# A change to a kernel

A Trainium2 kernel in Tile. Each change is traced through the code before it is run; then its result is given, and at the end why.

## The inputs

From the reference program:

~~~python
kernel_name = 'mk_seq_postln_d1_jaxref_r8_310f0e'
~~~

The reference program's inputs, by name, type and shape:

~~~text
L0_attn_x: float32 [16, 512, 128]
L0_attn_Wq: float32 [128, 128]
L0_attn_Wk: float32 [128, 128]
L0_attn_Wv: float32 [128, 128]
L0_attn_Wo: float32 [128, 128]
L0_attn_G1: float32 [128, 8]
L0_attn_G2: float32 [8, 128]
L0_attn_gamma: float32 [128]
L0_attn_beta: float32 [128]
L0_attn_theta: float32 [16, 1, 8]
L0_ffn_router_w: float32 [8, 128]
L0_ffn_rg: float32 [8, 128, 512]
L0_ffn_ru: float32 [8, 128, 512]
L0_ffn_rd: float32 [8, 512, 128]
L0_ffn_sg: float32 [128, 1024]
L0_ffn_su: float32 [128, 1024]
L0_ffn_sd: float32 [1024, 128]
~~~

## The kernel

This version passes the check below.

~~~python
import math
from contextlib import ExitStack
import concourse.bass as bass
import concourse.tile as tile
from concourse import mybir
from concourse.bass import ds, ts
from concourse.masks import make_identity
from concourse._compat import with_exitstack
F32 = mybir.dt.float32
I32 = mybir.dt.int32
AF = mybir.ActivationFunctionType
ALU = mybir.AluOpType
AX = mybir.AxisListType
PSUM = bass.MemoryType.PSUM
DRAM = bass.MemoryType.DRAM
ORDERED = {mybir.EngineType.PE, mybir.EngineType.Activation, mybir.EngineType.DVE, mybir.EngineType.Pool}
P = 128
B, N, D = 16, 512, 128
NC = N // P
T = B * N
NT = T // P
E, CAP, IR, IS = 8, 1280, 512, 1024
NS = CAP // P
NSLOT = E * CAP
LN_EPS = 1e-5
RMS_EPS = 2.0 ** -23
FLT_MIN = 2.0 ** -126
C1 = 6.28125
C2 = 2029.0 / 2 ** 20
C3 = 2.0 * math.pi - C1 - C2
MAGIC = 1.5 * 2.0 ** 23
PI_BELOW = 3.141592
@with_exitstack
def tile_kernel(
    ctx: ExitStack,
    tc: tile.TileContext,
    x: bass.AP,
    xt: bass.AP,
    wqkv: bass.AP,
    wo: bass.AP,
    g1t: bass.AP,
    g2: bass.AP,
    gamma: bass.AP,
    beta: bass.AP,
    theta: bass.AP,
    router_t: bass.AP,
    rg: bass.AP,
    ru: bass.AP,
    rd: bass.AP,
    sg: bass.AP,
    su: bass.AP,
    sd: bass.AP,
    out: bass.AP,
):
    nc = tc.nc
    outv = out.rearrange("(t p) d -> p t d", p=P)
    keep = ctx.enter_context(tc.tile_pool(name="keep", bufs=1))
    dram = ctx.enter_context(tc.tile_pool(name="dram", bufs=1, space=DRAM))
    small = ctx.enter_context(tc.tile_pool(name="small", bufs=4))
    hp = ctx.enter_context(tc.tile_pool(name="hid", bufs=3))
    sp = ctx.enter_context(tc.tile_pool(name="sil", bufs=2))
    xg_dram = dram.tile([NSLOT, D], F32, name="xg_dram")
    y_dram = dram.tile([NSLOT + P, D], F32, name="y_dram")
    ident = keep.tile([P, P], F32, name="ident")
    make_identity(nc, ident)
    neghalf = keep.tile([P, NT], F32, name="neghalf")
    nc.gpsimd.memset(neghalf, -0.5)
    x1 = keep.tile([P, NT, D], F32, name="x1")
    x1T = keep.tile([P, T], F32, name="x1T")
    base = x1T.rearrange("p (t d) -> p t d", d=D)
    rms = keep.tile([P, NT], F32, name="rms")
    logits = keep.tile([P, NT, E], F32, name="logits")
    wts = keep.tile([P, 2, NT], F32, name="wts")
    idx = keep.tile([P, 2, NT], I32, name="idx")
    sg_sb = keep.tile([P, IS], F32, name="sg_sb")
    su_sb = keep.tile([P, IS], F32, name="su_sb")
    sd_sb = keep.tile([P, IS // P, D], F32, name="sd_sb")
    def ln_stats(src, mv, n):
        st = small.tile([P, n, 6], F32, tag="st", name="st")
        for c in range(n):
            nc.vector.bn_stats(st[:, c, :], src[:, c, :])
        for c in range(n):
            nc.vector.bn_aggr(mv[:, c, :], st[:, c, :])
    def rstd_of(var, n, eps):
        ve = small.tile([P, n], F32, tag="ve", name="ve")
        nc.vector.tensor_scalar(ve, var, eps, None, ALU.add)
        r = small.tile([P, n], F32, tag="rstd", name="rstd")
        nc.gpsimd.tensor_tensor(r, ve, neghalf[:, :n], ALU.pow)
        return r
    def shared_steps(b):
        h = {}
        up, down = [], []
        seq = x1T[:, ts(b, N)]
        half = IS // P // 2
        def gate_half(i):
            if i % half == 0:
                h[i // half] = hp.tile([P, half, N], F32, tag="h", name=f"h_{b}_{i}")
            pool, tag = home["g"]
            pg = pool.tile([P, N], F32, tag=tag, name=f"pg_{b}_{i}")
            nc.tensor.matmul(pg, sg_sb[:, ts(i, P)], seq, start=True, stop=True)
            sl = sp.tile([P, N], F32, tag="sl", name=f"sl_{b}_{i}")
            nc.scalar.activation(sl, pg, AF.Silu)
            h["s", i] = sl
        def up_half(i):
            pool, tag = home["u"]
            pu = pool.tile([P, N], F32, tag=tag, name=f"pu_{b}_{i}")
            nc.tensor.matmul(pu, su_sb[:, ts(i, P)], seq, start=True, stop=True)
            nc.vector.tensor_tensor(h[i // half][:, i % half, :], h.pop(("s", i)), pu, ALU.mult)
        def down_half(c, k):
            if k == 0:
                pool, tag = home["d"]
                h["d"] = pool.tile([P, D], F32, tag=tag, name=f"pd_{b}_{c}")
            pd = h["d"]
            for i in range(k * half, k * half + half):
                nc.tensor.matmul(
                    pd, h[k][:, i - k * half, ts(c, P)], sd_sb[:, i, :], start=(i == 0), stop=(i == IS // P - 1)
                )
            if k == 1:
                t = b * NC + c
                nc.vector.tensor_tensor(base[:, t, :], pd, x1[:, t, :], ALU.add)
                done.add(t)
        for i in range(IS // P):
            up.append((b, UP_NS, lambda i=i: gate_half(i)))
            up.append((b, UP_NS, lambda i=i: up_half(i)))
        for c in range(NC):
            for k in range(2):
                down.append((b, DOWN_NS, lambda c=c, k=k: down_half(c, k)))
        return up, down
    home = {}
    done = set()
    UP_NS, DOWN_NS = 860, 440
    def shared_order(seqs):
        steps, behind = [], []
        for b in seqs:
            up, down = shared_steps(b)
            steps += up[:4] + behind + up[4:]
            behind = down
        return steps + behind
    feed = shared_order(range(B))
    groups = [(0, 4), (4, 8), (8, 11), (11, 13), (13, 15), (15, 16)]
    with ExitStack() as ph:
        cst = ph.enter_context(tc.tile_pool(name="cst", bufs=1))
        wk1 = ph.enter_context(tc.tile_pool(name="wk1", bufs=1))
        wk2 = ph.enter_context(tc.tile_pool(name="wk2", bufs=2))
        wk3 = ph.enter_context(tc.tile_pool(name="wk3", bufs=3))
        xp = ph.enter_context(tc.tile_pool(name="xp", bufs=4))
        etp = ph.enter_context(tc.tile_pool(name="etp", bufs=8))
        rp = ph.enter_context(tc.tile_pool(name="route", bufs=1))
        ps_e = ph.enter_context(tc.tile_pool(name="ps_e", bufs=4, space=PSUM))
        ps_w = ph.enter_context(tc.tile_pool(name="ps_w", bufs=4, space=PSUM))
        home.update(g=(ps_w, "w"), u=(ps_w, "w"), d=(ps_w, "w"))
        xs, xts = {}, {}
        def load_xT(b):
            xts[b] = xT = wk2.tile([P, N], F32, tag="xT", name=f"xT_{b}")
            nc.sync.dma_start(xT, xt[b])
        def load_x(b):
            xs[b] = x_sb = xp.tile([P, NC, D], F32, tag="x_sb", name=f"x_{b}")
            nc.sync.dma_start(x_sb, x[b].rearrange("(c p) d -> p c d", p=P))
        with tc.manual_schedule(engines=ORDERED):
            th_sb = cst.tile([P, D], F32, name="th_sb")
            nc.sync.dma_start(th_sb, theta.partition_broadcast(P))
            W = cst.tile([P, 4, D], F32, name="W")
            nc.scalar.dma_start(W[:, 0:3, :], wqkv.rearrange("p (a d) -> p a d", d=D))
            load_xT(0)
            g1t_sb = cst.tile([8, D], F32, name="g1t_sb")
            nc.scalar.dma_start(g1t_sb, g1t)
            g2_sb = cst.tile([8, D], F32, name="g2_sb")
            nc.scalar.dma_start(g2_sb, g2)
            half_pi = cst.tile([P, 1], F32, name="half_pi")
            nc.vector.memset(half_pi, math.pi / 2)
            warm = cst.tile([P, 1], F32, name="warm")
            nc.scalar.activation(warm, half_pi, AF.Silu)
            load_x(0)
            wo_sb = cst.tile([P, D], F32, name="wo_sb")
            rw_sb = cst.tile([P, 32], F32, name="rw_sb")
            nc.gpsimd.memset(rw_sb, 0.0)
            gam = cst.tile([P, D], F32, name="gam")
            bet = cst.tile([P, D], F32, name="bet")
            load_xT(1)
            load_x(1)
            nc.sync.dma_start(wo_sb, wo)
            nc.sync.dma_start(rw_sb[:, 0:E], router_t)
            nc.sync.dma_start(gam, gamma.partition_broadcast(P))
            nc.sync.dma_start(bet, beta.partition_broadcast(P))
            posi = cst.tile([P, NC], I32, name="posi")
            nc.gpsimd.iota(posi, pattern=[[P, NC]], base=0, channel_multiplier=1)
            pos = cst.tile([P, NC], F32, name="pos")
            nc.vector.tensor_copy(pos, posi)
            rowi = cst.tile([P, 1], I32, name="rowi")
            nc.gpsimd.iota(rowi, pattern=[[0, 1]], base=0, channel_multiplier=1)
            nc.vector.tensor_scalar(rowi, rowi, 16, None, ALU.bitwise_and)
            bitf = cst.tile([P, 1], F32, name="bitf")
            nc.vector.tensor_copy(bitf, rowi)
            par = cst.tile([P, 2], F32, name="par")
            nc.vector.tensor_scalar(par[:, 0:1], bitf, -1.0 / 16, 1.0, ALU.mult, ALU.add)
            nc.vector.tensor_scalar(par[:, 1:2], bitf, 1.0 / 16, None, ALU.mult)
            expi = cst.tile([P, E], I32, name="expi")
            nc.gpsimd.iota(expi, pattern=[[1, E]], base=0, channel_multiplier=0)
            expf = cst.tile([P, E], F32, name="expf")
            nc.vector.tensor_copy(expf, expi)
            first = cst.tile([P, E], F32, name="first")
            nc.vector.tensor_scalar(first, expf, -1.0, float(E), ALU.mult, ALU.add)
            startrow = cst.tile([P, E], F32, name="startrow")
            nc.vector.tensor_scalar(startrow, expf, float(CAP), float(-NSLOT), ALU.mult, ALU.add)
            count = cst.tile([P, E], F32, name="count")
            nc.vector.memset(count, 0.0)
            ones = cst.tile([P, P], F32, name="ones")
            nc.vector.memset(ones, 1.0)
            causal = cst.tile([P, P], F32, name="causal")
            nc.gpsimd.affine_select(
                causal, ones, pattern=[[1, P]], compare_op=ALU.is_ge, fill=0.0, base=0, channel_multiplier=-1
            )
            tri = cst.tile([P, P], F32, name="tri")
            nc.gpsimd.affine_select(
                tri, ones, pattern=[[1, P]], compare_op=ALU.is_gt, fill=0.0, base=0, channel_multiplier=-1
            )
            bmask = cst.tile([P, 64], F32, name="bmask")
            nc.gpsimd.memset(bmask, 1.0)
            nc.gpsimd.affine_select(
                bmask, bmask, pattern=[[-16, 8], [0, 8]], compare_op=ALU.is_ge, fill=0.0, base=0, channel_multiplier=1
            )
            nc.gpsimd.affine_select(
                bmask, bmask, pattern=[[16, 8], [0, 8]], compare_op=ALU.is_ge, fill=0.0, base=15, channel_multiplier=-1
            )
            NVP = 4
            vpads = []
            for i in range(NVP):
                vp = cst.tile([P, 4, 4, 40], F32, name=f"vpad{i}")
                nc.gpsimd.memset(vp, 0.0)
                vpads.append(vp)
            zer = cst.tile([P, D], F32, name="zer")
            nc.vector.memset(zer, 0.0)
            nc.sync.dma_start(y_dram[ds(NSLOT, P), :], zer)
            pg = ps_w.tile([P, D], F32, tag="w", name="pg12")
            nc.tensor.matmul(pg, g1t_sb, g2_sb, start=True, stop=True)
            cst_tok = cst.tile([P, NC, 2, 16, 2, 8], F32, name="cst_tok")
            ang = wk1.tile([P, NC, D], F32, tag="o", name="ang")
            turns_ = wk1.tile([P, NC, D], F32, tag="w", name="turns")
            for c0, c1 in ((0, 1), (1, NC)):
                a, k = ang[:, c0:c1, :], turns_[:, c0:c1, :]
                for c in range(c0, c1):
                    nc.vector.tensor_scalar(ang[:, c, :], th_sb, pos[:, c : c + 1], None, ALU.mult)
                nc.vector.tensor_scalar(k, a, 1.0 / (2.0 * math.pi), MAGIC, ALU.mult, ALU.add)
                nc.vector.tensor_scalar(k, k, MAGIC, None, ALU.subtract)
                for part in (C1, C2, C3):
                    nc.vector.scalar_tensor_tensor(a, k, -part, a, ALU.mult, ALU.add)
                nc.vector.tensor_scalar(a, a, -PI_BELOW, PI_BELOW, ALU.max, ALU.min)
                nc.vector.scalar_tensor_tensor(k, a, -1.0, a, ALU.mult, ALU.max)
                for c in range(c0, c1):
                    for s, (from_, scale, bias) in enumerate([(turns_, -1.0, half_pi), (ang, 1.0, 0.0)]):
                        nc.scalar.activation(
                            cst_tok[:, c, 0, :, s, :], from_[:, c, :].rearrange("p (h d) -> p h d", d=8), AF.Sin,
                            scale=scale, bias=bias,
                        )
                if c0 == 0:
                    nc.vector.tensor_copy(W[:, 3, :], pg)
            for c0, c1 in ((0, 1), (1, NC)):
                nc.vector.tensor_copy(
                    cst_tok[:, c0:c1, 1].rearrange("p c h s d -> p c (h s d)"),
                    cst_tok[:, c0:c1, 0].rearrange("p c h s d -> p c (h s d)"),
                )
            nc.vector.tensor_scalar(wo_sb, wo_sb, 0.5, None, ALU.mult)
        hats, qkt, ets, states, gates, oTs = {}, {}, {}, {}, {}, {}
        def project(t):
            b, c = divmod(t, NC)
            pq = ps_w.tile([P, 4, D], F32, tag="w", name=f"pq_{t}")
            nc.tensor.matmul(
                pq.rearrange("p a d -> p (a d)"), xts[b][:, ts(c, P)], W.rearrange("p a d -> p (a d)"),
                start=True, stop=True,
            )
            qk = wk2.tile([P, 2 * D], F32, tag="qk", name=f"qk_{t}")
            nc.scalar.activation(qk, pq[:, 0:2, :].rearrange("p a d -> p (a d)"), AF.Silu)
            if c == 0:
                gates[b] = wk2.tile([P, NC, D], F32, tag="gate", name=f"gate_{b}")
            nc.scalar.activation(gates[b][:, c, :], pq[:, 3, :], AF.Tanh, scale=0.5)
            nc.scalar.copy(
                vpads[t % NVP][:, :, :, 0:8], pq[:, 2, :].rearrange("p (a b d) -> p a b d", a=4, b=4)
            )
            hats[t] = hat = wk2.tile([P, 2, 2 * D], F32, tag="hat", name=f"hat_{t}")
            nc.vector.tensor_tensor(
                hat.rearrange("p a (h s d) -> p (a h) s d", s=2, d=8),
                qk.rearrange("p (h d) -> p h d", d=8).unsqueeze(2).to_broadcast([P, 32, 2, 8]),
                cst_tok[:, c].rearrange("p a h s d -> p (a h) s d"),
                ALU.mult,
            )
        def turn_over(t):
            hat = hats[t]
            pt = ps_w.tile([P, 2, 2, P], F32, tag="w", name=f"pt_{t}")
            for a in range(2):
                for s in range(2):
                    nc.tensor.transpose(pt[:, a, s, :], hat[:, a, ts(s, P)], ident)
            kT = wk2.tile([P, 2, P], F32, tag="kT", name=f"kT_{t}")
            nc.scalar.copy(kT, pt[:, 1])
            q2 = wk2.tile([P, 2, 2, P], F32, tag="q2", name=f"q2_{t}")
            for j in range(2):
                nc.scalar.activation(q2[:, :, j, :], pt[:, 0], AF.Copy, scale=par[:, j : j + 1])
            qT = wk3.tile([P, 2, P], F32, tag="qT", name=f"qT_{t}")
            nc.scalar.copy(qT, pt[:, 0])
            qkt[t] = (kT, q2, qT)
        def remember(t):
            b, c = divmod(t, NC)
            hat = hats.pop(t)
            if c + 1 == NC:
                return
            vp = vpads[t % NVP]
            pst = ps_w.tile([P, 2, 64], F32, tag="w", name=f"pst_{t}")
            for s in range(2):
                for i in range(4):
                    nc.tensor.matmul(
                        pst[32 * i : 32 * i + 32, s, :], hat[:, 1, ds(s * P + 32 * i, 32)],
                        vp[:, 2 * s : 2 * s + 2, :, 0:8], start=True, stop=True,
                    )
            states[t] = new = wk3.tile([P, 2, 64], F32, tag="state", name=f"state_{t}")
            mask = bmask.unsqueeze(1).to_broadcast([P, 2, 64])
            if c == 0:
                nc.vector.tensor_tensor(new, pst, mask, ALU.mult)
            else:
                add = wk2.tile([P, 2, 64], F32, tag="add", name=f"add_{t}")
                nc.vector.tensor_tensor(add, pst, mask, ALU.mult)
                nc.gpsimd.tensor_tensor(new, states[t - 1], add, ALU.add)
        def energies(t):
            kT, q2, _ = qkt[t]
            pes = [ps_e.tile([P, 4, P], F32, tag="e", name=f"pe_{t}_{g}") for g in range(4)]
            for s in range(2):
                for g in range(4):
                    rows = slice(32 * g, 32 * g + 32)
                    nc.tensor.matmul(
                        pes[g][:, 2 * s : 2 * s + 2, :], kT[rows, s, :], q2[rows, s, :, :], start=True, stop=True
                    )
            ets[t] = []
            for g in range(4):
                et = etp.tile([P, 4, P], F32, tag="et", name=f"et_{t}_{g}")
                nc.vector.tensor_tensor(et, pes[g], causal.unsqueeze(1).to_broadcast([P, 4, P]), ALU.mult)
                ets[t].append(et)
        def values(t):
            b, c = divmod(t, NC)
            et, vpf = ets.pop(t), vpads[t % NVP].rearrange("p a b d -> p (a b d)")
            _, _, qT = qkt.pop(t)
            pout = ps_w.tile([P, P], F32, tag="w", name=f"pout_{t}")
            if c > 0:
                state = states.pop(t - 1) if c == NC - 1 else states[t - 1]
                for a in (0, 2, 1, 3):
                    s = a // 2
                    nc.tensor.matmul(
                        pout[32 * a : 32 * a + 32, :], state[:, s, ts(a % 2, 32)], qT[:, s, :],
                        start=True, stop=False,
                    )
            for gg in range(2):
                for j in range(2):
                    for a in (0, 2, 1, 3):
                        s, g = a // 2, 2 * (a % 2) + gg
                        at = a * 160 + 32 * (2 * gg + j)
                        nc.tensor.matmul(
                            pout[32 * a : 32 * a + 32, :], vpf[:, at : at + 32], et[g][:, 2 * s + j, :],
                            start=(c == 0 and gg == 0 and j == 0), stop=(gg == 1 and j == 1),
                        )
            if c == 0:
                oTs[b] = wk2.tile([P, N], F32, tag="oT", name=f"oT_{b}")
            nc.scalar.copy(oTs[b][:, ts(c, P)], pout)
        def after(b):
            mine = slice(b * NC, b * NC + NC)
            oT, gate, x_sb = oTs.pop(b), gates.pop(b), xs.pop(b)
            po = ps_w.tile([P, NC, D], F32, tag="w", name=f"po_{b}")
            for c in range(NC):
                nc.tensor.matmul(po[:, c, :], oT[:, ts(c, P)], wo_sb, start=True, stop=True)
            nc.gpsimd.tensor_tensor(x_sb, x_sb, bet.unsqueeze(1).to_broadcast([P, NC, D]), ALU.add)
            yield
            o = wk1.tile([P, NC, D], F32, tag="o", name=f"o_{b}")
            nc.vector.scalar_tensor_tensor(o, gate, 1.0, po, ALU.add, ALU.mult)
            yield
            mv = small.tile([P, NC, 2], F32, tag="mv", name="mv")
            ln_stats(o, mv, NC)
            r = rstd_of(mv[:, :, 1], NC, LN_EPS)
            yield
            w = wk1.tile([P, NC, D], F32, tag="w", name=f"w_{b}")
            for c in range(NC):
                nc.vector.scalar_tensor_tensor(
                    w[:, c, :], o[:, c, :], mv[:, c, 0:1], gam, ALU.subtract, ALU.mult
                )
            yield
            for c in range(NC):
                nc.vector.scalar_tensor_tensor(
                    w[:, c, :], w[:, c, :], r[:, c : c + 1], x_sb[:, c, :], ALU.mult, ALU.add
                )
            yield
            mv2 = small.tile([P, NC, 2], F32, tag="mv2", name="mv2")
            ln_stats(w, mv2, NC)
            r2 = rstd_of(mv2[:, :, 1], NC, LN_EPS)
            yield
            yield
            nb = small.tile([P, NC], F32, tag="nb", name="nb")
            nc.vector.scalar_tensor_tensor(nb, mv2[:, :, 0], -1.0, r2, ALU.mult, ALU.mult)
            for c in range(NC):
                nc.scalar.activation(
                    x1[:, b * NC + c, :], w[:, c, :], AF.Identity, bias=nb[:, c : c + 1], scale=r2[:, c : c + 1]
                )
            sq = small.tile([P, NC], F32, tag="sq", name="sq")
            nc.vector.tensor_tensor(sq, r2, r2, ALU.mult)
            nc.vector.tensor_tensor(sq, sq, mv2[:, :, 1], ALU.mult)
            nc.vector.tensor_scalar(sq, sq, RMS_EPS, None, ALU.add)
            nc.gpsimd.tensor_tensor(rms[:, mine], sq, neghalf[:, :NC], ALU.pow)
            yield
            px1 = ps_w.tile([P, N], F32, tag="w", name=f"px1_{b}")
            for c in range(NC):
                nc.tensor.transpose(px1[:, ts(c, P)], x1[:, b * NC + c, :], ident)
            nc.scalar.copy(x1T[:, ts(b, N)], px1)
            yield "narrow"
            plg = ps_w.tile([P, P], F32, tag="w", name=f"plg_{b}")
            for c in range(NC):
                nc.tensor.matmul(
                    plg[32 * c : 32 * c + 32, :], rw_sb, x1T[:, ds(b * N + c * P, P)], start=True, stop=True
                )
            lg = wk1.tile([P, P], F32, tag="lg", name=f"lg_{b}")
            nc.scalar.copy(lg, plg)
            yield
            plt = ps_w.tile([P, NC, 32], F32, tag="w", name=f"plt_{b}")
            nc.tensor.transpose(plt.rearrange("p c e -> p (c e)"), lg, ident)
            nc.vector.tensor_copy(logits[:, mine, :], plt[:, :, 0:E])
        def route(b0, b1):
            t0, n = b0 * NC, (b1 - b0) * NC
            mine = slice(t0, t0 + n)
            def wide(name):
                return rp.tile([P, n, E], F32, tag=name, name=f"{name}_{b0}")
            def narrow(name):
                return rp.tile([P, n], F32, tag=name, name=f"{name}_{b0}")
            def by_token(t):
                return t.unsqueeze(2).to_broadcast([P, n, E])
            def by_expert(t):
                return t.unsqueeze(1).to_broadcast([P, n, E])
            prob = wide("prob")
            nc.vector.tensor_tensor(prob, logits[:, mine, :], by_token(rms[:, mine]), ALU.mult)
            yield
            top = narrow("top")
            nc.vector.tensor_reduce(top, prob, AX.X, ALU.max)
            yield
            nc.vector.tensor_tensor(prob, prob, by_token(top), ALU.subtract)
            yield "exp"
            nc.scalar.activation(prob, prob, AF.Exp)
            yield "wait"
            tot = narrow("tot")
            nc.vector.tensor_reduce(tot, prob, AX.X, ALU.add)
            yield
            nc.vector.reciprocal(tot, tot)
            yield
            nc.vector.tensor_tensor(prob, prob, by_token(tot), ALU.mult)
            yield
            nc.vector.scalar_tensor_tensor(prob, prob, FLT_MIN, prob, ALU.is_ge, ALU.mult)
            yield
            hots, tops = [], []
            tmp = wide("tmp")
            for k in range(2):
                m = narrow(f"m{k}")
                nc.vector.tensor_reduce(m, prob, AX.X, ALU.max)
                yield
                nc.vector.tensor_tensor(tmp, prob, by_token(m), ALU.is_equal)
                yield
                nc.vector.tensor_tensor(tmp, tmp, by_expert(first), ALU.mult)
                yield
                f = narrow(f"f{k}")
                nc.vector.tensor_reduce(f, tmp, AX.X, ALU.max)
                yield
                hot = wide(f"hot{k}")
                nc.vector.tensor_tensor(hot, tmp, by_token(f), ALU.is_equal)
                yield
                if k == 0:
                    nc.vector.scalar_tensor_tensor(prob, hot, -4.0, prob, ALU.mult, ALU.add)
                    yield
                hots.append(hot)
                tops.append(m)
            sel = wide("sel")
            nc.vector.tensor_tensor(sel, hots[0], hots[1], ALU.add)
            yield "wait"
            self_ = sel.rearrange("p t e -> p (t e)")
            pin = ps_w.tile([P, 2, n, E], F32, tag="w", name=f"pin_{b0}")
            nc.tensor.matmul(pin[:, 0].rearrange("p t e -> p (t e)"), tri, self_, start=True, stop=True)
            nc.tensor.matmul(pin[:, 1].rearrange("p t e -> p (t e)"), ones, self_, start=True, stop=True)
            inside = rp.tile([P, 2, n, E], F32, tag="inside", name=f"inside_{b0}")
            nc.scalar.copy(inside, pin)
            both = narrow("both")
            nc.vector.tensor_tensor(both, tops[0], tops[1], ALU.add)
            yield
            nc.vector.reciprocal(both, both)
            yield
            for k in range(2):
                nc.vector.tensor_tensor(wts[:, k, mine], tops[k], both, ALU.mult)
                yield
            sums = [rp.tile([P, n + 1, E], F32, tag=f"sum{i}", name=f"sum{i}_{b0}") for i in range(2)]
            nc.vector.tensor_copy(sums[0][:, 0, :], count)
            yield
            nc.vector.tensor_copy(sums[0][:, 1:, :], inside[:, 1])
            yield
            step, a = 1, 0
            while step <= n:
                s0, s1 = sums[a], sums[1 - a]
                nc.vector.tensor_tensor(s1[:, step:, :], s0[:, step:, :], s0[:, : n + 1 - step, :], ALU.add)
                nc.vector.tensor_copy(s1[:, :step, :], s0[:, :step, :])
                yield
                step, a = 2 * step, 1 - a
            nc.vector.tensor_copy(count, sums[a][:, n, :])
            rank = sums[a][:, :n, :]
            nc.vector.tensor_tensor(rank, rank, inside[:, 0], ALU.add)
            yield
            nc.vector.tensor_scalar(tmp, rank, float(CAP), None, ALU.is_lt)
            yield
            nc.vector.tensor_tensor(rank, rank, by_expert(startrow), ALU.add)
            yield
            nc.vector.tensor_tensor(rank, rank, tmp, ALU.mult)
            yield
            for k in range(2):
                nc.vector.tensor_tensor(tmp, rank, hots[k], ALU.mult)
                yield
                f = narrow(f"slot{k}")
                nc.vector.tensor_reduce(f, tmp, AX.X, ALU.add)
                yield
                nc.vector.tensor_scalar(idx[:, k, mine], f, float(NSLOT), None, ALU.add)
                scatters.extend((k, t) for t in range(t0, t0 + n))
                yield
        def scatter(k, t):
            i = nc.gpsimd.indirect_dma_start(
                out=xg_dram[:, :],
                out_offset=bass.IndirectOffsetOnAxis(ap=idx[:, k, t : t + 1], axis=0),
                in_=x1[:, t, :],
                in_offset=None,
                bounds_check=NSLOT - 1,
                oob_is_err=False,
            )
            tc.declare_no_dep(i.ins, group="scatter", reason="rows of different slots")
            tc.add_to_no_dep_group("scatter", i.ins)
        scatters = []
        ready = {}
        turns, todo, told = [], [], {}
        def advance(gens, slot=None):
            for g in list(gens):
                if told.get(id(g)) == slot:
                    told[id(g)] = next(g, gens)
                    if told[id(g)] is gens:
                        gens.remove(g)
                        del told[id(g)]
        def shared(t, n=1):
            ns = 0
            for _ in range(n):
                if feed and ready.get(feed[0][0], 10 ** 9) <= t:
                    _, took, f = feed.pop(0)
                    f()
                    ns += took
            return ns
        def sprinkle(t, n, slot=None):
            for _ in range(n):
                if not todo or t < todo[0][0]:
                    return
                g = todo[0][1]
                if told.get(id(g)) not in (None, slot):
                    return
                r = told[id(g)] = next(g, todo)
                if r is todo:
                    todo.pop(0)
                    del told[id(g)]
                if r is not None:
                    return
        def stopped(*what):
            if todo and told.get(id(todo[0][1])) in what:
                told[id(todo[0][1])] = None
                return True
            return False
        with tc.manual_schedule(engines=ORDERED):
            for t in range(-2, NT + 1):
                coming, here, left = 0 <= t + 2 < NT, 0 <= t < NT, 0 <= t - 1 < NT
                stopped("wait")
                if coming:
                    if (t + 2) % NC == 0 and 2 <= (t + 2) // NC + 1 < B:
                        load_xT((t + 2) // NC + 1)
                        load_x((t + 2) // NC + 1)
                    project(t + 2)
                if t == 2:
                    nc.sync.dma_start(sg_sb, sg)
                    nc.sync.dma_start(su_sb, su)
                    nc.sync.dma_start(sd_sb, sd.rearrange("(c p) d -> p c d", p=P))
                shared(t)
                sprinkle(t, 2)
                if 0 <= t + 1 < NT:
                    turn_over(t + 1)
                shared(t)
                advance(turns)
                if here:
                    energies(t)
                if stopped("exp"):
                    sprinkle(t, 1)
                if left:
                    values(t - 1)
                if 0 <= t + 1 < NT:
                    remember(t + 1)
                advance(turns, "narrow")
                advance(turns)
                sprinkle(t, 3)
                for _ in range(3):
                    if scatters:
                        scatter(*scatters.pop(0))
                if left and (t - 1) % NC == NC - 1:
                    b = (t - 1) // NC
                    turns.append(after(b))
                    ready[b] = t + 6
                    for b0, b1 in groups:
                        if b == b1 - 1:
                            todo.append([t + 7, route(b0, b1)])
            begun, sent, t, over = 0, 0, NT + 1, 12
            while turns or todo or scatters or over:
                if not (turns or todo or scatters):
                    over -= 1
                begun += shared(t) or UP_NS
                stopped("wait")
                if stopped("exp"):
                    sprinkle(t, 1)
                if t % 2 == 0:
                    advance(turns, "narrow")
                    advance(turns)
                if not turns and todo:
                    todo[0][0] = t
                sprinkle(t, 4)
                if scatters and begun >= sent:
                    scatter(*scatters.pop(0))
                    sent = max(sent, begun - 1300) + 1300
                t += 1
    with ExitStack() as ph:
        wp = ph.enter_context(tc.tile_pool(name="wexp", bufs=2))
        ep = ph.enter_context(tc.tile_pool(name="eio", bufs=2))
        esp = ph.enter_context(tc.tile_pool(name="esil", bufs=3))
        gp = ph.enter_context(tc.tile_pool(name="gath", bufs=12))
        fp = ph.enter_context(tc.tile_pool(name="fin", bufs=3))
        ps_g = ph.enter_context(tc.tile_pool(name="ps_g", bufs=3, space=PSUM))
        ps_d = ph.enter_context(tc.tile_pool(name="ps_d", bufs=2, space=PSUM))
        parts = [(0, 512), (512, 512), (1024, 256)]
        def rows_of(e):
            rg_sb = wp.tile([P, IR], F32, tag="rg", name=f"rg_{e}")
            nc.sync.dma_start(rg_sb, rg[e])
            ru_sb = wp.tile([P, IR], F32, tag="ru", name=f"ru_{e}")
            nc.sync.dma_start(ru_sb, ru[e])
            rd_sb = wp.tile([P, IR // P, D], F32, tag="rd", name=f"rd_{e}")
            nc.sync.dma_start(rd_sb, rd[e].rearrange("(c p) d -> p c d", p=P))
            xg = wp.tile([P, NS, D], F32, tag="xg", name=f"xg_{e}")
            nc.sync.dma_start(xg, xg_dram[ts(e, CAP), :].rearrange("(c p) d -> p c d", p=P))
            xgT = ep.tile([P, CAP], F32, tag="xgT", name=f"xgT_{e}")
            for o0, n in parts:
                pt = ps_d.tile([P, N], F32, tag="d", name=f"ept_{e}_{o0}")
                for c in range(n // P):
                    nc.tensor.transpose(pt[:, ts(c, P)], xg[:, o0 // P + c, :], ident)
                nc.vector.tensor_copy(xgT[:, ds(o0, n)], pt[:, :n])
            return rg_sb, ru_sb, rd_sb, xgT
        ready = rows_of(0)
        for e in range(E):
            rg_sb, ru_sb, rd_sb, xgT = ready
            y = ep.tile([P, NS, D], F32, tag="y", name=f"y_{e}")
            for o0, n in parts:
                h = ep.tile([P, IR // P, N], F32, tag="eh", name=f"eh_{e}_{o0}")
                for i in range(IR // P):
                    pg = ps_g.tile([P, N], F32, tag="g", name=f"peg_{e}_{o0}_{i}")
                    nc.tensor.matmul(pg[:, :n], rg_sb[:, ts(i, P)], xgT[:, ds(o0, n)], start=True, stop=True)
                    pu = ps_g.tile([P, N], F32, tag="u", name=f"peu_{e}_{o0}_{i}")
                    nc.tensor.matmul(pu[:, :n], ru_sb[:, ts(i, P)], xgT[:, ds(o0, n)], start=True, stop=True)
                    sl = esp.tile([P, N], F32, tag="sl", name=f"esl_{e}_{o0}_{i}")
                    nc.scalar.activation(sl[:, :n], pg[:, :n], AF.Silu)
                    nc.vector.tensor_tensor(h[:, i, :n], sl[:, :n], pu[:, :n], ALU.mult)
                if o0 == parts[-1][0] and e + 1 < E:
                    ready = rows_of(e + 1)
                pd = ps_d.tile([P, NC, D], F32, tag="d", name=f"ped_{e}_{o0}")
                for c in range(n // P):
                    for i in range(IR // P):
                        nc.tensor.matmul(
                            pd[:, c, :], h[:, i, ts(c, P)], rd_sb[:, i, :],
                            start=(i == 0), stop=(i == IR // P - 1),
                        )
                nc.scalar.copy(y[:, o0 // P : (o0 + n) // P, :], pd[:, : n // P, :])
            nc.scalar.dma_start(y_dram[ts(e, CAP), :].rearrange("(c p) d -> p c d", p=P), y)
        pairs, stats, outs = {}, {}, {}
        def gather(t):
            pairs[t] = ys = gp.tile([P, 2, D], F32, tag="y", name=f"y_{t}")
            for k in range(2):
                nc.gpsimd.indirect_dma_start(
                    out=ys[:, k, :],
                    out_offset=None,
                    in_=y_dram[:, :],
                    in_offset=bass.IndirectOffsetOnAxis(ap=idx[:, k, t : t + 1], axis=0),
                    bounds_check=NSLOT,
                    oob_is_err=False,
                )
        def add_up(t):
            ys = pairs.pop(t)
            for k in range(2):
                nc.vector.scalar_tensor_tensor(
                    base[:, t, :], ys[:, k, :], wts[:, k, t : t + 1], base[:, t, :], ALU.mult, ALU.add
                )
            lot = lot_of[t]
            if t == lot[0]:
                stats[lot] = small.tile([P, NC, 2], F32, tag="mv", name="mv")
            ln_stats(base[:, t : t + 1, :], stats[lot][:, t - lot[0] : t - lot[0] + 1, :], 1)
        def root(lot):
            n = lot[1] - lot[0]
            outs[lot] = rstd_of(stats[lot][:, :n, 1], n, LN_EPS)
        def put_out(lot):
            n = lot[1] - lot[0]
            mv, rs = stats.pop(lot), outs.pop(lot)
            nb = small.tile([P, n], F32, tag="nb", name="nb")
            nc.vector.scalar_tensor_tensor(nb, mv[:, :n, 0], -1.0, rs, ALU.mult, ALU.mult)
            res = fp.tile([P, n, D], F32, tag="res", name=f"res_{lot[0]}")
            for c in range(n):
                nc.scalar.activation(
                    res[:, c, :], base[:, lot[0] + c, :], AF.Identity, bias=nb[:, c : c + 1], scale=rs[:, c : c + 1]
                )
                if c == n - 1:
                    nc.sync.dma_start(outv[:, lot[0] : lot[1], :], res)
                yield
        lots = [(b * NC, b * NC + NC) for b in range(B - 1)] + [(t, t + 1) for t in range(NT - NC, NT)]
        lot_of = {t: lot for lot in lots for t in range(*lot)}
        home.update(g=(ps_g, "g"), u=(ps_g, "u"), d=(ps_d, "d"))
        with tc.manual_schedule(engines=ORDERED):
            now, PER, LAG = 0, 2700, 14000
            due, leaving, at = [], [], {}
            g, a = 0, 0
            while feed or a < NT or due or leaving:
                if feed:
                    _, took, f = feed.pop(0)
                    f()
                    now += took
                else:
                    now += 1500
                if g < NT and now >= PER * g:
                    gather(g)
                    at[g] = now
                    g += 1
                if a < g and now >= at[a] + LAG and a in done:
                    add_up(a)
                    lot = lot_of[a]
                    if a == lot[1] - 1:
                        wait = 2500 if feed else 0
                        due.append((now + wait, lambda lot=lot: root(lot)))
                        due.append((now + 3 * wait, lambda lot=lot: leaving.append(put_out(lot))))
                    a += 1
                while due and min(due, key=lambda d: d[0])[0] <= now:
                    d = min(due, key=lambda d: d[0])
                    due.remove(d)
                    d[1]()
                for _ in range(1 if feed else NC):
                    if leaving and next(leaving[0], due) is due:
                        leaving.pop(0)
def kernel(**inputs):
    import numpy as _np
    import concourse.bacc as _bacc
    import concourse.tile as _tile
    from concourse import mybir as _mybir
    from concourse.bass_utils import run_bass_kernel_spmd as _run
    a = {k.removeprefix("L0_").removeprefix("attn_").removeprefix("ffn_"): _np.asarray(v) for k, v in inputs.items()}
    arrays = {
        "x": a["x"],
        "xt": a["x"].transpose(0, 2, 1),
        "wqkv": _np.concatenate([a["Wq"], a["Wk"], a["Wv"]], axis=1),
        "wo": a["Wo"],
        "g1t": a["G1"].T,
        "g2": a["G2"],
        "gamma": a["gamma"],
        "beta": a["beta"],
        "theta": a["theta"].reshape(128),
        "router_t": a["router_w"].T,
        "rg": a["rg"],
        "ru": a["ru"],
        "rd": a["rd"],
        "sg": a["sg"],
        "su": a["su"],
        "sd": a["sd"],
    }
    arrays = {k: _np.ascontiguousarray(v) for k, v in arrays.items()}
    nc = _bacc.Bacc("TRN2", target_bir_lowering=False, num_devices=1)
    args = [
        nc.dram_tensor(k, v.shape, _mybir.dt.from_np(v.dtype), kind="ExternalInput").ap()
        for k, v in arrays.items()
    ]
    o = nc.dram_tensor("o", (T, D), _mybir.dt.float32, kind="ExternalOutput").ap()
    with _tile.TileContext(nc) as tc:
        tile_kernel(tc, *args, o)
    r = _run(nc, [arrays], core_ids=[0])
    return r.results[0]["o"].reshape(B, N, D)
~~~

## The check

Each version is built for the chip and then run in the instruction-level simulator with its race detector on. The run must end, and the outputs must be finite and agree with the reference within bounds. A version can fail by a data race, a semaphore race, a deadlock, NaN or inf, wrong values, a read of memory that it has not written, or a refusal by the build. The simulator fills memory that was never written with NaN and refuses most reads of bytes that still belong to an earlier tile. Tile gives a tile its slot at its first write; tiles of one tag take their slots in the order in which the code first writes them, while other ready work may be reordered; a deadlock over slots is found when the kernel is built.

## Change 1, to the kernel above

~~~diff
--- before.py
+++ after.py
@@ -137,7 +137,7 @@
             behind = down
         return steps + behind
     feed = shared_order(range(B))
-    groups = [(0, 4), (4, 8), (8, 11), (11, 13), (13, 15), (15, 16)]
+    groups = [(0, 4), (4, 8), (8, 10), (10, 12), (12, 14), (14, 15), (15, 16)]
     with ExitStack() as ph:
         cst = ph.enter_context(tc.tile_pool(name="cst", bufs=1))
         wk1 = ph.enter_context(tc.tile_pool(name="wk1", bufs=1))
@@ -204,6 +204,11 @@
             nc.vector.tensor_scalar(startrow, expf, float(CAP), float(-NSLOT), ALU.mult, ALU.add)
             count = cst.tile([P, E], F32, name="count")
             nc.vector.memset(count, 0.0)
+            goes_on = {}
+            for n in sorted({(b1 - b0) * NC for b0, b1 in groups}):
+                goes_on[n] = cst.tile([P, E, n + 1], F32, name=f"goes_on{n}")
+                nc.gpsimd.memset(goes_on[n], 1.0)
+                nc.gpsimd.memset(goes_on[n][:, :, 0], 0.0)
             ones = cst.tile([P, P], F32, name="ones")
             nc.vector.memset(ones, 1.0)
             causal = cst.tile([P, P], F32, name="causal")
@@ -446,75 +451,64 @@
             yield
             nc.vector.scalar_tensor_tensor(prob, prob, FLT_MIN, prob, ALU.is_ge, ALU.mult)
             yield
-            hots, tops = [], []
+            tops = rp.tile([P, 2, n], F32, tag="tops", name=f"tops_{b0}")
+            hots = rp.tile([P, 2, n, E], F32, tag="hots", name=f"hots_{b0}")
             tmp = wide("tmp")
             for k in range(2):
-                m = narrow(f"m{k}")
-                nc.vector.tensor_reduce(m, prob, AX.X, ALU.max)
+                nc.vector.tensor_reduce(tops[:, k, :], prob, AX.X, ALU.max)
                 yield
-                nc.vector.tensor_tensor(tmp, prob, by_token(m), ALU.is_equal)
+                nc.vector.tensor_tensor(tmp, prob, by_token(tops[:, k, :]), ALU.is_equal)
                 yield
                 nc.vector.tensor_tensor(tmp, tmp, by_expert(first), ALU.mult)
                 yield
-                f = narrow(f"f{k}")
+                f = narrow("f")
                 nc.vector.tensor_reduce(f, tmp, AX.X, ALU.max)
                 yield
-                hot = wide(f"hot{k}")
-                nc.vector.tensor_tensor(hot, tmp, by_token(f), ALU.is_equal)
+                nc.vector.tensor_tensor(hots[:, k], tmp, by_token(f), ALU.is_equal)
                 yield
                 if k == 0:
-                    nc.vector.scalar_tensor_tensor(prob, hot, -4.0, prob, ALU.mult, ALU.add)
+                    nc.vector.scalar_tensor_tensor(prob, hots[:, 0], -4.0, prob, ALU.mult, ALU.add)
                     yield
-                hots.append(hot)
-                tops.append(m)
             sel = wide("sel")
-            nc.vector.tensor_tensor(sel, hots[0], hots[1], ALU.add)
+            nc.vector.tensor_tensor(sel, hots[:, 0], hots[:, 1], ALU.add)
             yield "wait"
             self_ = sel.rearrange("p t e -> p (t e)")
             pin = ps_w.tile([P, 2, n, E], F32, tag="w", name=f"pin_{b0}")
             nc.tensor.matmul(pin[:, 0].rearrange("p t e -> p (t e)"), tri, self_, start=True, stop=True)
             nc.tensor.matmul(pin[:, 1].rearrange("p t e -> p (t e)"), ones, self_, start=True, stop=True)
-            inside = rp.tile([P, 2, n, E], F32, tag="inside", name=f"inside_{b0}")
-            nc.scalar.copy(inside, pin)
+            tots = rp.tile([P, E, n + 1], F32, tag="tots", name=f"tots_{b0}")
+            nc.scalar.copy(tots[:, :, 1:], pin[:, 1].rearrange("p t e -> p e t"))
+            inside = wide("inside")
+            nc.scalar.copy(inside, pin[:, 0])
+            nc.vector.tensor_copy(tots[:, :, 0], count)
             both = narrow("both")
-            nc.vector.tensor_tensor(both, tops[0], tops[1], ALU.add)
+            nc.vector.tensor_tensor(both, tops[:, 0, :], tops[:, 1, :], ALU.add)
             yield
             nc.vector.reciprocal(both, both)
             yield
-            for k in range(2):
-                nc.vector.tensor_tensor(wts[:, k, mine], tops[k], both, ALU.mult)
-                yield
-            sums = [rp.tile([P, n + 1, E], F32, tag=f"sum{i}", name=f"sum{i}_{b0}") for i in range(2)]
-            nc.vector.tensor_copy(sums[0][:, 0, :], count)
-            yield
-            nc.vector.tensor_copy(sums[0][:, 1:, :], inside[:, 1])
-            yield
-            step, a = 1, 0
-            while step <= n:
-                s0, s1 = sums[a], sums[1 - a]
-                nc.vector.tensor_tensor(s1[:, step:, :], s0[:, step:, :], s0[:, : n + 1 - step, :], ALU.add)
-                nc.vector.tensor_copy(s1[:, :step, :], s0[:, :step, :])
-                yield
-                step, a = 2 * step, 1 - a
-            nc.vector.tensor_copy(count, sums[a][:, n, :])
-            rank = sums[a][:, :n, :]
-            nc.vector.tensor_tensor(rank, rank, inside[:, 0], ALU.add)
-            yield
-            nc.vector.tensor_scalar(tmp, rank, float(CAP), None, ALU.is_lt)
-            yield
-            nc.vector.tensor_tensor(rank, rank, by_expert(startrow), ALU.add)
-            yield
-            nc.vector.tensor_tensor(rank, rank, tmp, ALU.mult)
-            yield
-            for k in range(2):
-                nc.vector.tensor_tensor(tmp, rank, hots[k], ALU.mult)
-                yield
-                f = narrow(f"slot{k}")
-                nc.vector.tensor_reduce(f, tmp, AX.X, ALU.add)
-                yield
-                nc.vector.tensor_scalar(idx[:, k, mine], f, float(NSLOT), None, ALU.add)
-                scatters.extend((k, t) for t in range(t0, t0 + n))
-                yield
+            nc.vector.tensor_tensor(wts[:, :, mine], tops, both.unsqueeze(1).to_broadcast([P, 2, n]), ALU.mult)
+            yield
+            sums = rp.tile([P, E, n + 1], F32, tag="sums", name=f"sums_{b0}")
+            nc.vector.tensor_tensor_scan(
+                sums.rearrange("p e t -> p (e t)"), goes_on[n].rearrange("p e t -> p (e t)"),
+                tots.rearrange("p e t -> p (e t)"), 0.0, ALU.mult, ALU.add,
+            )
+            yield
+            rank = wide("rank")
+            nc.vector.tensor_tensor(rank, sums[:, :, :n].rearrange("p e t -> p t e"), inside, ALU.add)
+            nc.vector.tensor_copy(count, sums[:, :, n])
+            yield
+            nc.vector.tensor_tensor(tmp, rank, by_expert(startrow), ALU.add)
+            yield
+            nc.vector.scalar_tensor_tensor(tmp, rank, float(CAP), tmp, ALU.is_lt, ALU.mult)
+            yield
+            nc.vector.tensor_tensor(hots, hots, tmp.unsqueeze(1).to_broadcast([P, 2, n, E]), ALU.mult)
+            yield
+            slot = rp.tile([P, 2, n], F32, tag="slot", name=f"slot_{b0}")
+            nc.vector.tensor_reduce(slot, hots, AX.X, ALU.add)
+            yield
+            nc.vector.tensor_scalar(idx[:, :, mine], slot, float(NSLOT), None, ALU.add)
+            scatters.extend((k, t) for t in range(t0, t0 + n) for k in range(2))
         def scatter(k, t):
             i = nc.gpsimd.indirect_dma_start(
                 out=xg_dram[:, :],
@@ -576,7 +570,7 @@
                     nc.sync.dma_start(su_sb, su)
                     nc.sync.dma_start(sd_sb, sd.rearrange("(c p) d -> p c d", p=P))
                 shared(t)
-                sprinkle(t, 2)
+                sprinkle(t, 3)
                 if 0 <= t + 1 < NT:
                     turn_over(t + 1)
                 shared(t)
@@ -591,8 +585,8 @@
                     remember(t + 1)
                 advance(turns, "narrow")
                 advance(turns)
-                sprinkle(t, 3)
-                for _ in range(3):
+                sprinkle(t, 4)
+                for _ in range(4 if t > NT - 10 else 3):
                     if scatters:
                         scatter(*scatters.pop(0))
                 if left and (t - 1) % NC == NC - 1:
~~~

### Trace

1. The diff, hunk by hunk.
 - `groups`: seven groups with n = 16, 16, 8, 8, 8, 4, 4 in place of six.
 - `goes_on[n]`: new `cst` tiles [P, E, n+1] for n = 4, 8, 16, set by two Pool memsets.
 - `route` inputs: `tops` [P,2,n] and `hots` [P,2,n,E] are single tiles, and `f` is one tag used twice.
 - `route` ranking: `tots`, `inside`, `sums`, `rank` and `slot` replace the doubling sum; a `tensor_tensor_scan` runs over [E, n+1]. `scatters` order becomes t outer, k inner, and the last yield goes.
 - Main loop: `sprinkle` budgets become 3 and 4, and up to 4 scatters are issued when `t > NT - 10`. The tail loop is unchanged.

2. Space. `goes_on` takes 544+288+160 = 992 bytes per partition. In `rp`, the five wide tiles, `hots`, `tots`, `sums` and the small tiles take about 5.2 KB, close to the former set. Growth is near 1 KB, so it closes as small.

3. Does the scan give the former ranks? `goes_on[n][:, :, 0]` is 0, so each expert row restarts at `tots[:, :, 0]`, which is `count`. Then sums[e,t] = count + totals of tiles 0..t-1. `sums[:, :, :n]` is the exclusive prefix and `sums[:, :, n]` the new count, as the doubling loop gave. ACT writes `tots[:, :, 1:]` and DVE writes `tots[:, :, 0]`: all n+1 columns are written before the scan. Values agree.

4. Are the operands legal? `pin` is at most 2*16*8*4 = 1024 bytes, inside one 2 KiB bank, and is read by ACT, which the Trainium skill allows. Pool touches only SBUF with the memsets. `hots` times broadcast `tmp` has three free dims, and so has the `slot` reduction's input. The is_lt form gives (rank < CAP) * (rank + startrow), the same value; a dropped token gets slot 0, hence idx NSLOT, the zero row of `y_dram`.

5. Does the reused tag `f` lose data? The first `f` is read by `hots[:, 0]` before the second is written, both on DVE in program order, with Tile ordering the slot release. `hots` is overwritten only after `sel` and the prob update have read it. No loss.

6. Scatter: idx for both k is written before `scatters.extend`, and the pairs remain (k, t). The order changes nothing, since the rows go to distinct slots.

7. The new pacing decides when `route` reads `logits` and `rms`. `sprinkle` checks only `t < todo[0][0]` and the told state. Is every logit written in program order before `prob` reads it? `after(b)` has 11 segments: po, o, stats, w, w, stats2, empty, x1/rms, px1 ("narrow"), plg, plt/logits.

8. Inside the main loop, each trip advances two segments. `after(b)` appended at t = 4b+4 does segments 1-2 at t+1, 3-4 at t+2, 5-6 at t+3, 7-8 at t+4, and 9, 10, 11 at t+5 (mid, narrow, end). The route starts at t+7, so it is behind. This covers b up to 13.

9. The tail advances only on `t % 2 == 0`. `after(14)` is appended at t = 60, does segments 1-8 through t = 64, 9 at t = 66, and 10 and 11 at t = 68. `after(15)` is appended at t = 64, after that trip's advances. It does 1 at 66, 2 at 68, 3 at 70, 4 at 72, 5 at 74, 6 at 76, 7 at 78, 8 (rms) at 80, 9 at 82, 10 and 11 at 84. So `logits[:, 60:64]` is written at trip 84.

10. New route segments: 1 prob, 2 top, 3 subtract ("exp"), 4 Exp ("wait"), 5-8, k=0 is 9-14, k=1 is 15-19, 20 sel ("wait"), 21 pin to both, 22, 23 wts, 24 scan, 25 rank, 26, 27, 28, 29 slot, 30 idx and end. That is 30, against 41 before for n = 8.

11. Trips of the main loop for a route starting at T: T does 1-4; T+1 5-11; T+2 12-18; T+3 19-20; T+4 21-27; T+5 28-30. Group (8,10) runs 47-52 and (10,12) runs 55-60. No backlog.

12. Group (12,14) starts at 63: 1-4; t = 64: 5-11. Tail, four per trip: 65: 12-15; 66: 16-19; 67: 20; 68: 21-24; 69: 25-28; 70: 29-30, popped.

13. Group (14,15) has start 67 and is taken at 71. Does it read b = 14 early? Its logits came at 68, so this group is safe. It runs 71: 1-3; 72: 4; 73: 5-8; 74: 9-12; 75: 13-16; 76: 17-20; 77: 21-24; 78: 25-28; 79: 29-30, popped.

14. Group (15,16) carries start 56+8+7 = 71. At t = 80, `t < todo[0][0]` is false, so `sprinkle(t, 4)` runs segment 1: `prob, logits[:, mine, :], by_token(rms[:, mine])` with mine = 60:64. `rms` was written at trip 80 before it; `logits` for 60:64 is emitted only at trip 84. The line `if not turns and todo: todo[0][0] = t` can only release a route, never hold one while `turns` is nonempty.

15. Check against the earlier code. There (8,11) ended at 61, (11,13) began in that same trip and ended at 72, and (13,15) ran 73-84. (15,16) began at 85, one trip after the logits. The shorter route and larger budgets removed that margin.

16. Does anything else order the read? DVE is in `ORDERED`, so the prob multiply precedes the `logits` copy on DVE. Tile sees a later write, a write-after-read, and adds no wait for data. `logits` is a `keep` tile with bufs=1, and no other line writes columns 60:64. The bytes are unwritten at that read.

17. Weighing: the scan, operands, tags and space close. The early read of `logits[:, 60:64]` follows from trace-time counting alone, so it occurs on every schedule. NaN, and wrong routing of the last batch, would be its consequences; the read itself comes first. The forecast is a failure by a read of never-written memory.

Verdict before the run: it reads memory that it has not written, or goes out of bounds (chance of passing: 4 in 100).

### Result

The version read memory that it had not written, or went out of bounds.

~~~text
RuntimeError: Attempt to read data for sbuf tensor logits_81 (id: 11) accessed memory that's uninitialized
~~~

## Trying a fix

Step 14 of the trace found this, resting on step 9: `logits_81` (id: 11) is the `logits` tile, whose columns 60:64 trip 80 reads before trip 84 writes them. The message names no columns. The repair must hold each route until its last batch's logits are emitted.

~~~diff
--- before.py
+++ after.py
@@ -422,4 +422,5 @@
             nc.tensor.transpose(plt.rearrange("p c e -> p (c e)"), lg, ident)
             nc.vector.tensor_copy(logits[:, mine, :], plt[:, :, 0:E])
+            scored.add(b)
         def route(b0, b1):
             t0, n = b0 * NC, (b1 - b0) * NC
@@ -524,4 +525,5 @@
         ready = {}
         turns, todo, told = [], [], {}
+        scored = set()
         def advance(gens, slot=None):
             for g in list(gens):
@@ -541,5 +543,5 @@
         def sprinkle(t, n, slot=None):
             for _ in range(n):
-                if not todo or t < todo[0][0]:
+                if not todo or t < todo[0][0] or todo[0][2] not in scored:
                     return
                 g = todo[0][1]
@@ -596,5 +598,5 @@
                     for b0, b1 in groups:
                         if b == b1 - 1:
-                            todo.append([t + 7, route(b0, b1)])
+                            todo.append([t + 7, route(b0, b1), b])
             begun, sent, t, over = 0, 0, NT + 1, 12
             while turns or todo or scatters or over:
~~~

Batches finish in order, so the last batch in `scored` implies the whole group's `logits` and `rms` are emitted. Group (15,16) now starts at trip 84, after the advances in that trip; earlier groups keep their trips. `turns` still drains without `todo`, so the tail loop ends. No tile or space is added. What remains is a fault hidden behind the stopped run, in the new scan or the last scatters; steps 3 to 6 support those values. Chance of passing: 91 in 100.

The patched version passed the check.

The run confirms that the early read of `logits` is gone and that nothing behind it, the scan and the last scatters included, fails the check; the patched version was not run on a chip. The patch cures the fault by releasing a route only after the emission of its last `logits` copy. It gives up the start of route (15,16) at trip 80. Change 1 stays whole. The same test covers `rms`, whose write comes earlier in `after`.

## Why change 1 failed

The rule comes from the code: DVE is in `ORDERED`, so emission order is the order there, and a wait cannot supply data whose write is emitted after the read. Before the change only the pacing protected these lines: the longer route (13,15) kept the last route back until 85.

The fault is not only the simulator's: on hardware the last four token tiles would be routed on whatever bytes those SBUF columns then held (not run).

The trace in hindsight. Steps 8 to 15 decided it, and their counts hold: the 11 segments of `after`, the 30 of the new route, the trips of the last groups, and the earlier schedule that step 15 sets beside them. The 992 bytes of `goes_on` in step 2 hold too.

The wrong routing that step 17 names as a consequence stays not run, since the simulator stopped at the read. The scan, operands and tag reuse of steps 3 to 5 stand unchanged in the patched version, so its pass supports them in the simulator. No second fault showed.

To carry over. When a change shortens a step-wise generator or raises its budget, recount the trips at which its reads are emitted against those of the writes they need, above all in a drain loop that advances the writer more slowly. A start gated on a trip number rather than on the write having been emitted is safe only for the pacings in which the first read is in fact emitted after the write. Here the gate was 71 before and after the change, and only the queue ahead had held the start back to 85.
